# A change to a kernel

A Trainium2 kernel in raw Bass. Each change is traced through the code before it is run; then its result is given, and at the end why.

## The inputs

From the reference program:

~~~python
kernel_name = 'mk_conv_seq_d2_conv_nchw1024_07f928'
~~~

The reference program's inputs, by name, type and shape:

~~~text
x: float32 [2, 1024, 32, 32]
L0_conv_log_A: float32 [32]
L0_conv_w_dt: float32 [32]
L0_conv_b_dt: float32 []
L0_conv_g_ssm: float32 [32, 32]
L0_conv_b_ssm: float32 [32, 32]
L0_conv_g_ffn: float32 [32, 32]
L0_conv_b_ffn: float32 [32, 32]
L0_conv_W1: float32 [1024, 4096]
L0_conv_bb1: float32 [4096]
L0_conv_W2: float32 [4096, 1024]
L0_conv_bb2: float32 [1024]
L1_conv_Wt: float32 [512, 1024]
L1_conv_Wp: float32 [512, 1024]
L1_conv_Wg: float32 [512, 1024]
L1_conv_Wz: float32 [1024, 512]
L1_conv_gn_w: float32 [1024]
L1_conv_gn_b: float32 [1024]
~~~

## The kernel

This version passes the check below. Parts that the changes do not touch are left out, as marked.

~~~python
import math
import concourse.bass as bass
from concourse import mybir
F32 = mybir.dt.float32
F32R = mybir.dt.float32r
ACT = mybir.ActivationFunctionType
ALU = mybir.AluOpType
AX_X = mybir.AxisListType.X
P = 128
HALF = 512
B, S, ED, HID, CP = 2, 1024, 1024, 4096, 512
D = 32
ST, KT = S // P, ED // P
JB = 4
ROUNDS = HID // P // JB
OT = CP // P
RPT = P // D
LN_EPS = 1e-5
GAMMA = 1e-4
ALPHA2 = [(2.0 * GAMMA) ** k / math.factorial(k) * math.exp(-2.0 * GAMMA) for k in range(3)]
W1_SLABS = HID // P
SLABS = 2 * W1_SLABS + 4 * OT
TILES_FF = 2 * W1_SLABS
TILES_GP = TILES_FF + 4 * OT
TILES_T = TILES_GP + 2 * OT
TILES = TILES_T + 2 * ST
ROWS_Y = 1 + ST * ROUNDS
TR_AT = 1
BC_AT = 10
BACK_AT = BC_AT + KT // 2
BACKS = 2 * (2 * ST - BACK_AT)
CONST_DMAS = 1 + 2 * RPT
ACT_NORM = ST // 2
NORMS = 2 * ST - ACT_NORM
X_ACT = ST // 2
C_GS, C_BS, C_GF, C_BF, C_B1, C_GN, C_BN = 0, 8, 16, 24, 32, 64, 72
COLS = 80
def build(nc, x, slabs, w2, cols, bb2, w_dt, log_a, b_dt, consts, spread, out):
    K = 1024
    start = -(-nc.sbuf_base // 64) * 64
    def at(name, offset, shape, dt=F32):
        return nc.alloc_sbuf_tensor_at(name, shape, dt, offset=start + offset)
    acc = [at("acc0", 0, [P, ST, ED]), at("acc1", 32 * K, [P, ST, ED])]
    act_hi = [at("act_hi0", 32 * K, [P, KT, S], F32R), at("act_hi1", 0, [P, KT, S], F32R)]
    act_lo = at("act_lo", 64 * K, [P, KT, S], F32R)
    xe = at("xe", 32 * K, [P, ST, ED])
    hs = at("hs", 64 * K, [P, KT, S])
    hid_hi = at("hid_hi", 96 * K, [P, JB, S], F32R)
    hid_lo = at("hid_lo", 112 * K, [P, JB, S], F32R)
    xn = at("xn", 96 * K, [P, ST, ED])
    gsb = at("gsb", 96 * K, [P, OT, S])
    pg = at("pg", 112 * K, [P, 2, S])
    ppg = at("ppg", 120 * K, [P, S])
    w2_hi = at("w2_hi", 128 * K, [P, JB, ED], F32R)
    w2_lo = at("w2_lo", 144 * K, [P, JB, ED], F32R)
    zsb = at("zsb", 128 * K, [P, ST, ED])
    x_land = [xe, at("x_land1", 128 * K, [P, ST, ED])]
    w1_hi = at("w1_hi", 160 * K, [P, 2, ED], F32R)
    w1_lo = at("w1_lo", 168 * K, [P, 2, ED], F32R)
    raw = at("raw", 176 * K, [P, 2, ED])
    part = at("part", 184 * K, [P, 4, HALF])
    dec = at("dec", 184 * K, [P, 2, S // 4])
    decay_hi = at("decay_hi", 186 * K, [P, S], F32R)
    decay_lo = at("decay_lo", 192 * K, [P, S], F32R)
    bb2_b = at("bb2_b", 192 * K, [P, ED])
    spread_in = at("spread_in", 128 * K, [P, KT, P])
    spread_s = at("spread_s", 196 * K, [P, KT, P], F32R)
    o = 200 * K
    const_s = at("const_s", o, [P, P + KT * D]); o += 4 * (P + KT * D)
    ones = at("ones", o, [P, P]); o += 4 * P
    dtw = at("dtw", o, [P, KT, D]); o += 4 * KT * D
    col = at("col", o, [P, COLS]); o += 4 * COLS
    wcol = at("wcol", o, [P, 8]); o += 32
    drow = at("drow", o, [P, 8]); o += 32
    st6 = at("st6", o, [P, ST, 2, 6]); o += 48 * ST
    zst = at("zst", o, [P, 2 * ST, 6]); o += 24 * 2 * ST
    mv = at("mv", o, [P, ST, 2]); o += 8 * ST
    ve = at("ve", o, [P, ST]); o += 4 * ST
    rstd = at("rstd", o, [P, ST]); o += 4 * ST
    nmr = at("nmr", o, [P, ST]); o += 4 * ST
    mhalf = at("mhalf", o, [P, 8]); o += 32
    b1g = at("b1g", o, [P, 8]); o += 32
    gsum = at("gsum", o, [P, 2 * OT]); o += 8 * OT
    psum1 = at("psum1", o, [P, 2, OT]); o += 8 * OT
    s3 = at("s3", o, [P, 8]); o += 32
# ... lines 86 to 94 left out
    A = nc.alloc_psum_tensor("A", [P, 4, HALF], F32)
    C = nc.alloc_psum_tensor("C", [P, 4, HALF], F32)
    def pair(t, i):
        return t[:, 2 * (i % 2):2 * (i % 2) + 2, :]
    def flat(ap):
        return ap.rearrange("p a c -> p (a c)")
    sem = {}
    for n in ("const_in", "slab_in0", "slab_in1", "out_done", "ones_ready", "drow_ready", "negA_ready", "dtw_ready",
              "stats", "rows_ready", "ve_ready", "rstd_ready", "norm_ready", "tr_done", "xnT_ready", "dt_done", "xr_in", "spread_in", "tables_in", "bb2_in", "fn_lo", "nmr_ready", "norm_act", "x_norm_act", "xnT_dve", "decay_zero", "decay_hi_ready", "spread_ready", "fn_hi",
              "abs_ready", "relu_ready", "exp_ready", "log_ready", "sp_ready", "decay_ready", "bc_done", "scanned",
              "back_done", "radd_done", "bb2_added", "fn_tr_done", "fn_parts", "fn_split",
              "w_hi_ready", "w_ready", "tileA", "gelu_parts", "hid_split", "tileC", "yadded",
              "x1_hi", "x1_split", "g_ready", "pg_ready", "p_used", "s3_ready", "tot_done", "coef_ready",
              "t_lin", "t_used", "y_parts", "y_split", "z_ready", "z_stats", "zmv_ready", "mu_done", "mu_ready",
              "zw_ready", "var_done", "zve_ready", "zrstd_ready", "zscale_ready", "zbias_ready", "zn_ready",
              "add_dve", "add_pool", "dve_c", "alpha_ready", "b1_ready"):
        sem[n] = nc.alloc_semaphore(n)
    x_in = [nc.alloc_semaphore(f"x_in{i}") for i in range(ST)]
    slab_in = [sem["slab_in0"], sem["slab_in1"]]
    def slab_pos(g, j):
        return 8 * g + (0, 1, 4, 6)[j]
    W2_POS = (2, 3, 5, 7)
    def load_slab(sp, b, pos, slot, src):
        if not (isinstance(pos, int) and pos + SLABS * b < 2):
            sp.wait_ge(sem["w_ready"], pos + SLABS * b - 1)
        sp.dma_start(raw[:, slot, :], src).then_inc(slab_in[slot], 16)
    with nc.Block() as block:
        def adds(b):
            on_pool = [c for c in range(ST) if c % 2 or (b + 1 < B and c == ST - 2)]
            return on_pool, [c for c in range(ST) if c not in on_pool]
        def adds_before(b, who):
            return sum(len(adds(i)[who]) for i in range(b))
        def added(b, c):
            who = 0 if c in adds(b)[0] else 1
            return ("add_pool", "add_dve")[who], adds_before(b, who) + adds(b)[who].index(c) + 1
        def xnT(b, h):
            if b:
                return "xnT_ready", 2 * KT * b - KT // 2 + h + 1
            if h < KT:
                return "xnT_ready", h + 1
            return ("xnT_dve", (h - KT) // 2 + 1) if h % 2 else ("xnT_ready", KT + (h - KT) // 2 + 1)
        @block.sync
        def _(sp):
            def load_x(b, dst, sems, tiles=range(ST)):
                for st in tiles:
                    sp.dma_start(dst[:, st, :], x[b, st * P:(st + 1) * P, :]).then_inc(sems[st % len(sems)], 16)
# ... lines 141 to 147 left out
            def load_bb2(b):
                sp.wait_ge(sem["bc_done"], KT * (b + 1))
                sp.dma_start(bb2_b[:], bb2.partition_broadcast(P)).then_inc(sem["bb2_in"], 16)
            load_bb2(0)
            for b in range(B):
# ... lines 153 to 162 left out
                for m in range(W1_SLABS + 2, W1_SLABS + 4 * OT):
                    load_slab(sp, b, m + W1_SLABS, m % 2, slabs[m])
                    x0 = 2 * (m - W1_SLABS - 3)
                    if b + 1 < B and 0 <= x0 < ST:
                        if x0 == 0:
                            sp.wait_ge(sem["tileC"], ROWS_Y * (b + 1))
# ... lines 169 to 179 left out
            sp.wait_ge(sem["out_done"], 16 * ST * B)
        def fn_cut(i):
            return (slice(None), i % KT, slice(i // KT * HALF, (i // KT + 1) * HALF))
        def fn_bank(i):
            if i < KT:
                return C[:, i % 4, :]
            i = (i - KT) % 6
            return A[:, 2 * i + 1, :] if i < 2 else C[:, i - 2, :]
        @block.gpsimd
        def _(pool):
            pool.memset(ones[:], 1.0).then_inc(sem["ones_ready"], 1)
            pool.memset(mhalf[:], -0.5).then_inc(sem["ones_ready"], 1)
            def low(b, pos, slot, hi, lo):
                pool.wait_ge(sem["w_hi_ready"], SLABS * b + pos + 1)
                nc.gpsimd.tensor_tensor(lo, raw[:, slot, :], hi.bitcast(F32), ALU.subtract).then_inc(sem["w_ready"], 1)
            def low1(b, pos, ring):
                low(b, pos, pos_slot(pos), w1_hi[:, ring, :], w1_lo[:, ring, :])
            def pos_slot(pos):
                return pos % 2
            def inv_std(n, tiles, negative_mean=False, together=1):
                for st in tiles[::together]:
                    c = slice(st, st + together)
                    pool.wait_ge(sem["stats"], n + st + together)
                    nc.gpsimd.tensor_scalar(ve[:, c], mv[:, c, 1], LN_EPS, None, ALU.add).then_inc(sem["ve_ready"], together)
                    pool.wait_ge(sem["ve_ready"], n + st + together)
                    nc.gpsimd.tensor_tensor(rstd[:, c], ve[:, c], mhalf[:, 0:together], ALU.pow)\
                        .then_inc(sem["rstd_ready"], together)
                    if negative_mean and st < ACT_NORM:
                        pool.wait_ge(sem["rstd_ready"], n + st + together)
                        for t in range(st, st + together):
                            nc.gpsimd.tensor_scalar(nmr[:, t:t + 1], mv[:, t, 0:1], rstd[:, t:t + 1], -1.0, ALU.mult, ALU.mult)\
                                .then_inc(sem["nmr_ready"], 1)
            def z_inv_std(b):
                pool.wait_ge(sem["zve_ready"], b + 1)
                nc.gpsimd.tensor_tensor(zw[:, 3:4], zw[:, 2:3], mhalf[:, 0:1], ALU.pow).then_inc(sem["zrstd_ready"], 1)
            def z_adds(b, tiles):
                for c in tiles:
                    pool.wait_ge(sem["zn_ready"], ST * b + c + 1)
                    nc.gpsimd.tensor_tensor(zsb[:, c, :], zsb[:, c, :], acc[b][:, c, :], ALU.add)\
                        .then_inc(sem["add_pool"], 1)
            def clear_decay():
                for part_of in (decay_hi, decay_lo):
                    nc.gpsimd.memset(part_of[:].bitcast(F32), 0.0).then_inc(sem["decay_zero"], 1)
            clear_decay()
            pool.wait_ge(sem["ones_ready"], 2)
            inv_std(0, range(ST), negative_mean=True)
            low1(0, 0, 0)
            low1(0, 1, 1)
            for b in range(B):
                n0 = 2 * ST * b + ST
                if b == 0:
                    inv_std(n0, range(ST), negative_mean=True)
                else:
                    on_pool = adds(b - 1)[0]
                    z_inv_std(b - 1)
                    z_adds(b - 1, on_pool[:2])
                    inv_std(n0, range(ST // 2), negative_mean=True, together=4)
                    z_adds(b - 1, on_pool[2:3])
                    inv_std(n0, range(ST // 2, ST), together=4)
                    z_adds(b - 1, on_pool[3:])
                for i in range(1, 2 * KT, 2):
                    cut = fn_cut(i)
                    pool.wait_ge(sem["fn_hi"], 2 * KT * b + i + 1)
                    nc.gpsimd.tensor_tensor(act_lo[cut], part[:, i % 4, :], act_hi[b][cut].bitcast(F32), ALU.subtract)\
                        .then_inc(sem["fn_lo"], 1)
                with pool.Fori(0, ROUNDS) as g:
                    low(b, 8 * g + 2, 0, w2_hi[:, 0, :], w2_lo[:, 0, :])
                    low(b, 8 * g + 3, 1, w2_hi[:, 1, :], w2_lo[:, 1, :])
                    low(b, 8 * g + 4, 0, w1_hi[:, 0, :], w1_lo[:, 0, :])
                    low(b, 8 * g + 5, 1, w2_hi[:, 2, :], w2_lo[:, 2, :])
                    low(b, 8 * g + 6, 0, w1_hi[:, 1, :], w1_lo[:, 1, :])
                    low(b, 8 * g + 7, 1, w2_hi[:, 3, :], w2_lo[:, 3, :])
                    low(b, 8 * g + 8, 0, w1_hi[:, 0, :], w1_lo[:, 0, :])
                    low(b, 8 * g + 9, 1, w1_hi[:, 1, :], w1_lo[:, 1, :])
                for m in range(W1_SLABS + 2, W1_SLABS + 4 * OT):
                    if b + 1 < B and W1_SLABS + 3 * OT <= m < W1_SLABS + 3 * OT + 2:
                        h = (m - W1_SLABS - 3 * OT) * ST // 2
                        inv_std(2 * ST * (b + 1), range(h, h + ST // 2))
                    if b + 1 < B and m == W1_SLABS + 4 * OT - 2:
                        pool.wait_ge(sem["y_split"], 2 * OT * (b + 1))
                        clear_decay()
                    low1(b, m + W1_SLABS, m % 2)
                if b + 1 < B:
                    low1(b + 1, 0, 0)
                    low1(b + 1, 1, 1)
            z_inv_std(B - 1)
            z_adds(B - 1, adds(B - 1)[0])
        @block.scalar
        def _(act):
            def high(b, pos, loads, slot, dst, free):
                act.wait_ge(slab_in[slot], 16 * loads)
                if free:
                    act.wait_ge(sem[free[0]], free[1])
                nc.scalar.activation(dst, raw[:, slot, :], ACT.Copy).then_inc(sem["w_hi_ready"], 1)
            def high1(b, m):
                pos = m if m < 2 else m + W1_SLABS
                last = m - 2 if m >= 2 else m + W1_SLABS + 4 * OT - 2
                done = 2 * (last + 1) if last < W1_SLABS + 3 * OT else TILES_T + 4 * (last - W1_SLABS - 3 * OT + 1)
                done += TILES * (b if m >= 2 else b - 1)
                high(b, pos, SLABS // 2 * b + pos // 2 + 1, pos % 2, w1_hi[:, m % 2, :], ("tileA", done) if done > 0 else None)
            def transposed(b, h):
                k, n = h % KT, h // KT
                act.wait_ge(sem["tr_done"], 2 * KT * b + h + 1)
                nc.scalar.activation(hs[:, k, n * HALF:(n + 1) * HALF], C[:, h % 3, :], ACT.Identity,
                                     bias=col[:, C_BS + k:C_BS + k + 1], scale=col[:, C_GS + k:C_GS + k + 1])\
                    .then_inc(sem["xnT_ready"], 1)
            def z_norm(b):
                act.wait_ge(sem["zbias_ready"], b + 1)
                for c in range(ST):
                    nc.scalar.activation(zsb[:, c, :], zsb[:, c, :], ACT.Identity, bias=zbias[:, c:c + 1],
                                         scale=zscale[:, c:c + 1]).then_inc(sem["zn_ready"], 1)
            act.dma_start(drow[:, 2:3], b_dt.partition_broadcast(P)).then_inc(sem["const_in"], 16)
            for q in range(RPT):
# ... lines 293 to 308 left out
            def decays(b):
                act.wait_ge(sem["abs_ready"], b + 1)
                nc.scalar.activation(dec[:, 0, :], dec[:, 0, :], ACT.Exp).then_inc(sem["exp_ready"], 1)
                act.wait_ge(sem["exp_ready"], b + 1)
                nc.scalar.activation(dec[:, 0, :], dec[:, 0, :], ACT.Ln, bias=ones[:, 0:1]).then_inc(sem["log_ready"], 1)
                act.wait_ge(sem["sp_ready"], b + 1)
                nc.scalar.activation(dec[:, 0, :], dec[:, 1, :], ACT.Exp, scale=drow[:, 3:4])
                act.wait_ge(sem["decay_zero"], 2 * (b + 1))
                for j in range(4):
                    q = slice(j * D, (j + 1) * D)
                    nc.scalar.activation(decay_hi[q, j * S // 4:(j + 1) * S // 4], dec[q, 1, :], ACT.Exp, scale=drow[q, 3:4])\
                        .then_inc(sem["decay_hi_ready"], 1)
# ... lines 321 to 323 left out
            for b in range(B):
# ... lines 325 to 330 left out
                for i in range(2 * KT):
                    k = i % KT
                    act.wait_ge(sem["fn_tr_done"], 2 * KT * b + i + 1)
                    if i >= 4:
                        act.wait_ge(sem["fn_lo" if i % 2 else "fn_split"], KT * b + (i - 4) // 2 + 1)
                    nc.scalar.activation(part[:, i % 4, :], fn_bank(i), ACT.Identity, bias=col[:, C_BF + k:C_BF + k + 1],
                                         scale=col[:, C_GF + k:C_GF + k + 1]).then_inc(sem["fn_parts"], 1)
                if b:
                    act.wait_ge(sem["out_done"], 16 * ST * b)
                act.wait_ge(sem["fn_split"], KT * (b + 1))
                act.wait_ge(sem["fn_lo"], KT * (b + 1))
                def gelus(g, j):
                    for n in range(2):
                        i = 2 * j + n
                        u = TILES_FF * b + 8 * g + i
                        act.wait_ge(sem["tileA"], TILES * b + 8 * g + (3 if isinstance(g, int) and i == 1 else i + 1))
                        if not isinstance(u, int) or u >= 4:
                            act.wait_ge(sem["hid_split"], u - 3)
                        nc.scalar.activation(part[:, i % 4, :], A[:, i % 4, :], ACT.Gelu, bias=b1g[:, j:j + 1])
                        nc.scalar.activation(hid_hi[:, j, n * HALF:(n + 1) * HALF], A[:, i % 4, :], ACT.Gelu,
                                             bias=b1g[:, j:j + 1]).then_inc(sem["gelu_parts"], 1)
                def ff_round(g):
                    n0 = SLABS // 2 * b + 4 * g + 2
                    u0 = TILES * b + 8 * g
                    last = ("tileC", ROWS_Y * b + ST * g + 1)
                    high(b, 8 * g + 2, n0, 0, w2_hi[:, 0, :], last)
                    high(b, 8 * g + 3, n0, 1, w2_hi[:, 1, :], None)
                    act.wait_ge(sem["b1_ready"], ROUNDS * b + g + 1)
                    gelus(g, 0)
                    high(b, 8 * g + 4, n0 + 1, 0, w1_hi[:, 0, :], ("tileA", u0 + (3 if isinstance(g, int) else 2)))
                    high(b, 8 * g + 5, n0 + 1, 1, w2_hi[:, 2, :], None)
                    gelus(g, 1)
                    high(b, 8 * g + 6, n0 + 2, 0, w1_hi[:, 1, :], ("tileA", u0 + 4))
                    high(b, 8 * g + 7, n0 + 2, 1, w2_hi[:, 3, :], None)
                    gelus(g, 2)
                    gelus(g, 3)
                    high(b, 8 * g + 8, n0 + 3, 0, w1_hi[:, 0, :], ("tileA", u0 + 6))
                    high(b, 8 * g + 9, n0 + 3, 1, w1_hi[:, 1, :], ("tileA", u0 + 8))
                ff_round(0)
                with act.Fori(1, ROUNDS) as g:
# ... lines 371 to 382 left out
                for i in range(2 * OT):
                    act.wait_ge(sem["t_used"], 2 * OT * b + i + 1)
                    nc.scalar.activation(part[:, i % 4, :], part[:, i % 4, :], ACT.Identity, bias=coef[:, 0:1])\
                        .then_inc(sem["y_parts"], 1)
# ... lines 387 to 391 left out
                for i in range(2 * ST):
                    act.wait_ge(sem["tileA"], TILES * b + TILES_T + i + 1)
                    if b + 1 < B and i % 2 == 0:
                        act.wait_ge(sem["norm_ready"], NORMS * (b + 1) - X_ACT + i // 2 + 1)
                    nc.scalar.activation(zsb[:, i // 2, (i % 2) * HALF:(i % 2 + 1) * HALF], A[:, i % 4, :], ACT.Copy)\
                        .then_inc(sem["z_ready"], 1)
                    if b + 1 < B and TR_AT <= i < TR_AT + KT:
                        transposed(b + 1, 2 * (i - TR_AT))
                        transposed(b + 1, 2 * (i - TR_AT) + 1)
                    if b + 1 < B and i == TR_AT + KT - 1:
                        decays(b + 1)
                    if i % 4 == 3 and i < 8:
                        high1(b, W1_SLABS + 3 * OT + 2 + i // 4)
                    elif i == 11 and b + 1 < B:
                        high1(b + 1, 0)
                if b + 1 < B:
# ... lines 408 to 410 left out
        def _(dve):
            chain = [0]
            def link(ins):
                chain[0] += 1
                ins.then_inc(sem["dve_c"], 1)
                dve.wait_ge(sem["dve_c"], chain[0])
# ... lines 417 to 419 left out
            def normalise(n, st, src, dst):
                dve.wait_ge(sem["rstd_ready"], n + st + 1)
                nc.vector.tensor_scalar(dst[:, st, :], src[:, st, :], mv[:, st, 0:1], rstd[:, st:st + 1],
                                        ALU.subtract, ALU.mult).then_inc(sem["norm_ready"], 1)
            def split_part(i, name, v, dst):
                dve.wait_ge(sem[name], v)
                return nc.vector.tensor_tensor(dst[0], part[:, i % 4, :], dst[1].bitcast(F32), ALU.subtract)
            def minus_abs(b):
                dve.wait_ge(sem["dt_done"], b + 1)
                V = C[:, 3, 0:S // 4]
                nc.vector.tensor_scalar(dec[:, 0, :], V, drow[:, 2:3], 0.0, ALU.add, ALU.min)
                nc.vector.tensor_scalar(dec[:, 1, :], V, drow[:, 2:3], 0.0, ALU.add, ALU.max).then_inc(sem["relu_ready"], 1)
                dve.wait_ge(sem["relu_ready"], b + 1)
                nc.vector.tensor_tensor(dec[:, 0, :], dec[:, 0, :], dec[:, 1, :], ALU.subtract).then_inc(sem["abs_ready"], 1)
            def tile_stats(n, st, src):
                for h in range(2):
                    i = nc.vector.bn_stats(st6[:, st, h, :], src[:, st, h * HALF:(h + 1) * HALF])
                i.then_inc(sem["rows_ready"], 1)
            def tile_mv(n, st):
                dve.wait_ge(sem["rows_ready"], n + st + 1)
                nc.vector.bn_aggr(mv[:, st, :], st6[:, st, :, :].rearrange("p a c -> p (a c)")).then_inc(sem["stats"], 1)
            def x_stats(b, st):
                dve.wait_ge(x_in[st], 16 * (b + 1))
                tile_stats(2 * ST * b, st, x_land[b])
                if st:
                    tile_mv(2 * ST * b, st - 1)
            def z_add(b, c):
                dve.wait_ge(sem["zn_ready"], ST * b + c + 1)
                nc.vector.tensor_tensor(zsb[:, c, :], zsb[:, c, :], acc[b][:, c, :], ALU.add).then_inc(sem["add_dve"], 1)
            for st in range(ST):
# ... lines 450 to 452 left out
                if st == ST - 2:
                    dve.wait_ge(sem["tables_in"], 32)
                    dve.wait_ge(sem["const_in"], 16 * CONST_DMAS)
                    nc.vector.tensor_scalar(dtw[:], mask, wcol[:, 0:1], None, ALU.mult).then_inc(sem["dtw_ready"], 1)
            tile_mv(0, ST - 1)
            for st in range(ST - 2, ST):
# ... lines 459 to 466 left out
            def softplus(b):
                dve.wait_ge(sem["log_ready"], b + 1)
                nc.vector.tensor_tensor(dec[:, 1, :], dec[:, 1, :], dec[:, 0, :], ALU.add).then_inc(sem["sp_ready"], 1)
            def decay_split(b):
                dve.wait_ge(sem["decay_zero"], 2 * (b + 1))
                for j in range(4):
                    cut = (slice(j * D, (j + 1) * D), slice(j * S // 4, (j + 1) * S // 4))
                    dve.wait_ge(sem["decay_hi_ready"], 4 * b + j + 1)
                    nc.vector.tensor_tensor(decay_lo[cut], dec[cut[0], 0, :], decay_hi[cut].bitcast(F32), ALU.subtract)\
                        .then_inc(sem["decay_ready"], 1)
# ... lines 477 to 480 left out
            def scan(b, k):
                dve.wait_ge(sem["bc_done"], KT * b + k + 1)
                nc.vector.tensor_tensor_scan(hs[:, k, :], flat(pair(C if b else A, k)), hs[:, k, :], 0.0, ALU.mult, ALU.add)\
                    .then_inc(sem["scanned"], 1)
            def residual(b, k):
                if k == 0:
                    dve.wait_ge(sem["xr_in"], 16 * ST * (b + 1))
                dve.wait_ge(sem["back_done"], KT * b + k + 1)
                c = slice(k * P, (k + 1) * P)
                nc.vector.tensor_tensor(acc[b][:, :, c], flat(pair(C, k)).rearrange("p (s c) -> p s c", s=ST),
                                        acc[b][:, :, c], ALU.add).then_inc(sem["radd_done"], 1)
            for b in range(B):
                n0 = 2 * ST * b
                if b == 0:
                    for k in range(KT + 1):
                        if k < KT:
                            scan(0, k)
                        if k:
                            residual(0, k - 1)
                else:
                    for k in range(BACKS + 2, KT):
                        residual(b, k)
                dve.wait_ge(sem["radd_done"], KT * (b + 1))
                def ln_stats(st):
                    tile_stats(n0 + ST, st, acc[b])
                    if st:
                        tile_mv(n0 + ST, st - 1)
                def fn_part(i):
                    if i < 2 * KT:
                        if b and i < KT:
                            name, v = added(b - 1, i)
                            dve.wait_ge(sem[name], v)
                        dve.wait_ge(sem["fn_parts"], 2 * KT * b + i + 1)
                        nc.vector.tensor_copy(act_hi[b][fn_cut(i)], part[:, i % 4, :]).then_inc(sem["fn_hi"], 1)
                    if i % 2:
                        h = i - 1
                        split_part(h, "fn_hi", 2 * KT * b + h + 1, (act_lo[fn_cut(h)], act_hi[b][fn_cut(h)]))\
                            .then_inc(sem["fn_split"], 1)
                for st in range(ST):
                    ln_stats(st)
                tile_mv(n0 + ST, ST - 1)
                if b:
                    for c in adds(b - 1)[1]:
                        z_add(b - 1, c)
                for i in range(2 * KT):
                    fn_part(i)
                    if i < ST - ACT_NORM:
                        normalise(n0 + ST, ACT_NORM + i, acc[b], xn)
                dve.wait_ge(sem["norm_act"], ACT_NORM * (b + 1))
                def hid_parts(g):
                    for i in range(2 * JB):
                        cut = (slice(None), i // 2, slice((i % 2) * HALF, (i % 2 + 1) * HALF))
                        split_part(i, "gelu_parts", TILES_FF * b + 8 * g + i + 1, (hid_lo[cut], hid_hi[cut]))\
                            .then_inc(sem["hid_split"], 1)
                def round_bias(g):
                    nc.vector.tensor_scalar(b1g[:, 0:JB], col[:, bass.ds(C_B1 + JB * g, JB)], 0.0, None, ALU.add)\
                        .then_inc(sem["b1_ready"], 1)
                round_bias(0)
                def add_y(g, st):
                    dve.wait_ge(sem["tileC"], ROWS_Y * b + ST * g + st + 2)
                    nc.vector.tensor_tensor(acc[b][:, st, :], flat(pair(C, st)), acc[b][:, st, :], ALU.add)\
                        .then_inc(sem["yadded"], 1)
                def x1_part(st):
                    dve.wait_ge(sem["x1_hi"], ST * b + st + 1)
                    nc.vector.tensor_tensor(act_lo[:, st, :], acc[b][:, st, :], act_hi[b][:, st, :].bitcast(F32), ALU.subtract)\
                        .then_inc(sem["x1_split"], 1)
# ... lines 547 to 581 left out
                for i in range(2 * OT + 1):
                    if i < 2 * OT:
# ... lines 584 to 589 left out
                        nc.vector.tensor_tensor(part[:, i % 4, :], A[:, i % 4, :], part[:, i % 4, :], ALU.mult)\
                            .then_inc(sem["t_used"], 1)
                    if i:
                        h = i - 1
                        cut = (slice(None), h // 2, slice((h % 2) * HALF, (h % 2 + 1) * HALF))
                        split_part(h, "y_parts", 2 * (2 * OT * b + i), (hid_lo[cut], hid_hi[cut])).then_inc(sem["y_split"], 1)
                    if b + 1 < B and i < ST:
                        x_stats(b + 1, i)
                if b + 1 < B:
                    n1 = 2 * ST * (b + 1)
                    tile_mv(n1, ST - 1)
                    dve.wait_ge(sem["tileA"], TILES * b + TILES_T)
                    for st in range(ST // 2):
                        normalise(n1, st, x_land[b + 1], xe)
                for i in range(2 * ST):
                    dve.wait_ge(sem["z_ready"], 2 * ST * b + i + 1)
                    nc.vector.bn_stats(zst[:, i, :], zsb[:, i // 2, (i % 2) * HALF:(i % 2 + 1) * HALF])\
                        .then_inc(sem["z_stats"], 1)
                    if b + 1 < B:
                        if i == 0:
                            for st in range(ST // 2, ST):
                                normalise(n1, st, x_land[b + 1], xe)
                        elif i == TR_AT + KT - 1:
                            minus_abs(b + 1)
                            softplus(b + 1)
                            decay_split(b + 1)
                        elif i >= BACK_AT:
                            residual(b + 1, 2 * (i - BACK_AT))
                            residual(b + 1, 2 * (i - BACK_AT) + 1)
                        elif i >= BC_AT:
                            scan(b + 1, 2 * (i - BC_AT))
                            scan(b + 1, 2 * (i - BC_AT) + 1)
                dve.wait_ge(sem["z_stats"], 2 * ST * (b + 1))
                nc.vector.bn_aggr(zmv[:, 0:2], zst[:].rearrange("p a c -> p (a c)")).then_inc(sem["zmv_ready"], 1)
                dve.wait_ge(sem["zmv_ready"], b + 1)
                if b + 1 < B:
                    residual(b + 1, BACKS)
                dve.wait_ge(sem["mu_done"], b + 1)
                link(nc.vector.tensor_scalar(zmv[:, 2:3], A[:, 3, 0:1], 1.0 / P, None, ALU.mult))
                link(nc.vector.tensor_tensor(zmv[:, 3:4], zmv[:, 0:1], zmv[:, 2:3], ALU.subtract))
                link(nc.vector.tensor_tensor(zmv[:, 4:5], zmv[:, 3:4], zmv[:, 3:4], ALU.mult))
                nc.vector.tensor_tensor(zw[:, 0:1], zmv[:, 4:5], zmv[:, 1:2], ALU.add).then_inc(sem["zw_ready"], 1)
                if b + 1 < B:
                    residual(b + 1, BACKS + 1)
                dve.wait_ge(sem["var_done"], b + 1)
                nc.vector.tensor_scalar(zw[:, 2:3], A[:, 3, 8:9], 1.0 / P, LN_EPS, ALU.mult, ALU.add)\
                    .then_inc(sem["zve_ready"], 1)
                dve.wait_ge(sem["zrstd_ready"], b + 1)
                nc.vector.tensor_scalar(zscale[:], col[:, C_GN:C_GN + ST], zw[:, 3:4], None, ALU.mult)\
                    .then_inc(sem["zscale_ready"], 1)
                dve.wait_ge(sem["zscale_ready"], b + 1)
                link(nc.vector.tensor_scalar(zbias[:], zscale[:], zmv[:, 2:3], -1.0, ALU.mult, ALU.mult))
                nc.vector.tensor_tensor(zbias[:], zbias[:], col[:, C_BN:C_BN + ST], ALU.add).then_inc(sem["zbias_ready"], 1)
            for c in adds(B - 1)[1]:
                z_add(B - 1, c)
        @block.tensor
        def _(pe):
            def three(dst, hi, lo, rhs_hi, rhs_lo, first, last):
                nc.tensor.matmul(dst, hi, rhs_hi, start=first, stop=False)
                nc.tensor.matmul(dst, hi, rhs_lo, start=False, stop=False)
                return nc.tensor.matmul(dst, lo, rhs_hi, start=False, stop=last)
            def slab_tile(bank, ring, n, off=0, kn=KT, width=P, before=None):
                for k in range(kn):
                    if before:
                        before(k)
                    c = slice(k * width + off, k * width + off + P)
                    r = slice(n * HALF, (n + 1) * HALF)
                    last = three(A[:, bank, :], w1_hi[:, ring, c], w1_lo[:, ring, c], act_hi[b][:, k, r], act_lo[:, k, r],
                                 k == 0, k == kn - 1)
                return last.then_inc(sem["tileA"], 1)
            pe.wait_ge(sem["tables_in"], 32)
            pe.wait_ge(sem["ones_ready"], 2)
            def transpose_x(b, h):
                k, n = h % KT, h // KT
                if k == 0 and b == 0 and n == 0:
                    pe.wait_ge(sem["x_norm_act"], X_ACT)
                elif k == 0:
                    pe.wait_ge(sem["norm_ready"], NORMS * b - X_ACT + ST // 2 * (n + 1))
                if h >= 3:
                    name, v = xnT(b, h - 3)
                    pe.wait_ge(sem[name], v)
                for q in range(ST // 2):
                    i = nc.tensor.transpose(C[:, h % 3, q * P:(q + 1) * P],
                                            xe[:, n * ST // 2 + q, k * P:(k + 1) * P], ident)
                i.then_inc(sem["tr_done"], 1)
            def rows_dt(b, h):
                k, n = h % KT, h // KT
                name, v = xnT(b, h)
                pe.wait_ge(sem[name], v)
                for j in (2 * n, 2 * n + 1):
                    i = nc.tensor.matmul(C[j * D:(j + 1) * D, 3, 0:S // 4], dtw[:, k, :],
                                         hs[:, k, j * S // 4:(j + 1) * S // 4], start=k == 0, stop=k == KT - 1)
                if h == 2 * KT - 1:
                    i.then_inc(sem["dt_done"], 1)
            for h in range(2 * KT):
                transpose_x(0, h)
                if h == 2:
                    pe.wait_ge(sem["dtw_ready"], 1)
                if h >= 2:
                    rows_dt(0, h - 2)
            rows_dt(0, 2 * KT - 2)
            rows_dt(0, 2 * KT - 1)
            pe.wait_ge(sem["spread_ready"], 1)
            def spread_decay(b, k):
                if k >= 2:
                    pe.wait_ge(sem["scanned"], KT * b + k - 1)
                for n in range(2):
                    for low, decay in enumerate((decay_hi, decay_lo)):
                        i = nc.tensor.matmul(pair(C if b else A, k)[:, n, :], spread_s[:, k, :],
                                             decay[:, n * HALF:(n + 1) * HALF], start=not low, stop=low == 1)
                i.then_inc(sem["bc_done"], 1)
            def scan_back(b, k):
                pe.wait_ge(sem["scanned"], KT * b + k + 1)
                if k >= 2:
                    pe.wait_ge(sem["radd_done"], KT * b + k - 1)
                dst = flat(pair(C, k))
                for st in range(ST):
                    i = nc.tensor.transpose(dst[:, st * P:(st + 1) * P], hs[:, k, st * P:(st + 1) * P], ident)
                i.then_inc(sem["back_done"], 1)
            pe.wait_ge(sem["decay_ready"], 4)
            for k in range(KT + 1):
                if k < KT:
                    spread_decay(0, k)
                if k:
                    scan_back(0, k - 1)
            for b in range(B):
                if b:
                    for k in range(BACKS + 2, KT):
                        scan_back(b, k)
                def transpose_fn(i):
                    n, k = i // KT, i % KT
                    if k == 0 and n == 0:
                        pe.wait_ge(sem["norm_act"], ACT_NORM * (b + 1))
                    elif k == 0:
                        pe.wait_ge(sem["norm_ready"], NORMS * (b + 1) - X_ACT)
                    if 4 <= i < KT:
                        pe.wait_ge(sem["fn_parts"], 2 * KT * b + i - 3)
                    elif i >= KT + 2:
                        pe.wait_ge(sem["fn_parts"], 2 * KT * b + i - 5)
                    for q in range(ST // 2):
                        ins = nc.tensor.transpose(fn_bank(i)[:, q * P:(q + 1) * P],
                                                  xn[:, n * ST // 2 + q, k * P:(k + 1) * P], ident)
                        if i == 0 and q == 0:
                            ins.then_inc(sem["tileC"], 1)
                    ins.then_inc(sem["fn_tr_done"], 1)
                pe.wait_ge(sem["radd_done"], KT * (b + 1))
                for i in range(KT):
                    transpose_fn(i)
                def ff_round(g):
                    for i in (0, 2, 1, 3, 4, 5, 6, 7) if isinstance(g, int) else range(2 * JB):
                        j, n = i // 2, i % 2
                        if n == 0:
                            pe.wait_ge(sem["w_ready"], SLABS * b + slab_pos(g, j) + 1)
                        if not isinstance(g, int) or i >= 4:
                            pe.wait_ge(sem["gelu_parts"], TILES_FF * b + 8 * g + i - 3)
                        if isinstance(g, int) and i == 1:
                            pe.wait_ge(sem["fn_split"], KT * (b + 1))
                            pe.wait_ge(sem["fn_lo"], KT * (b + 1))
                        slab_tile(i % 4, j % 2, n, before=feature_tile if isinstance(g, int) and i == 0 else None)
                    for st in range(ST):
                        v = ST * ROUNDS * b + ST * g + st
                        if not isinstance(v, int) or v >= 2:
                            pe.wait_ge(sem["yadded"], v - 1)
                        for j in range(JB):
                            if st == 0:
                                pe.wait_ge(sem["w_ready"], SLABS * b + 8 * g + W2_POS[j] + 1)
                                pe.wait_ge(sem["hid_split"], TILES_FF * b + 8 * g + 2 * j + 2)
                            s = slice(st * P, (st + 1) * P)
                            for n in range(2):
                                r = slice(n * HALF, (n + 1) * HALF)
                                ins = three(pair(C, st)[:, n, :], hid_hi[:, j, s], hid_lo[:, j, s], w2_hi[:, j, r],
                                            w2_lo[:, j, r], j == 0, j == JB - 1)
                        ins.then_inc(sem["tileC"], 1)
                def feature_tile(k):
                    transpose_fn(KT + k)
                    pe.wait_ge(sem["fn_lo" if k % 2 else "fn_split"], KT * b + k // 2 + 1)
                ff_round(0)
                with pe.Fori(1, ROUNDS) as g:
                    ff_round(g)
                def gp_tiles(o):
                    for w in range(2):
                        pe.wait_ge(sem["w_ready"], SLABS * b + 2 * W1_SLABS + 2 * o + w + 1)
                        if isinstance(o, int):
                            pe.wait_ge(sem["gelu_parts"], TILES_FF * (b + 1))
                        elif w == 0:
                            pe.wait_ge(sem["g_ready"], 2 * OT * b + 2 * o)
                        else:
                            pe.wait_ge(sem["p_used"], OT * b + o)
                        for n in range(2):
                            for k in range(KT):
                                if isinstance(o, int) and w == 0 and n == 0:
                                    pe.wait_ge(sem["x1_split"], ST * b + k + 1)
                                c = slice(k * P, (k + 1) * P)
                                r = slice(n * HALF, (n + 1) * HALF)
                                ins = three(A[:, 2 * w + n, :], w1_hi[:, w, c], w1_lo[:, w, c], act_hi[b][:, k, r],
                                            act_lo[:, k, r], k == 0, k == KT - 1)
                            ins.then_inc(sem["tileA"], 1)
                gp_tiles(0)
                with pe.Fori(1, OT) as o:
                    gp_tiles(o)
                def t_tile(o, i):
                    if i % 2 == 0:
                        pe.wait_ge(sem["w_ready"], SLABS * b + 2 * W1_SLABS + 2 * OT + o + 1)
                    slab_tile(i % 4, (i // 2) % 2, i % 2)
                pe.wait_ge(sem["g_ready"], 2 * OT * (b + 1))
                for i in range(2):
                    t_tile(0, i)
                pe.wait_ge(sem["s3_ready"], b + 1)
                nc.tensor.matmul(C[:, 0, 0:3], ones[:], s3[:, 0:3], start=True, stop=True).then_inc(sem["tot_done"], 1)
                pe.wait_ge(sem["p_used"], OT * (b + 1))
                for i in range(2, 2 * OT):
                    if i >= 4:
                        pe.wait_ge(sem["t_used"], 2 * OT * b + i - 3)
                    t_tile(i // 2, i)
                pe.wait_ge(sem["t_used"], 2 * OT * (b + 1))
                for i in range(2 * ST):
                    q, sub, n = i // 4, (i // 2) % 2, i % 2
                    if i % 4 == 0:
                        pe.wait_ge(sem["w_ready"], SLABS * b + 2 * W1_SLABS + 3 * OT + q + 1)
                    if i >= 4:
                        pe.wait_ge(sem["z_ready"], 2 * ST * b + i - 3)
                    for k in range(OT):
                        if i < 2:
                            pe.wait_ge(sem["y_split"], 2 * OT * b + 2 * k + n + 1)
                        c = slice(k * 2 * P + sub * P, k * 2 * P + (sub + 1) * P)
                        r = slice(n * HALF, (n + 1) * HALF)
                        ins = three(A[:, i % 4, :], w1_hi[:, q % 2, c], w1_lo[:, q % 2, c], hid_hi[:, k, r],
                                    hid_lo[:, k, r], k == 0, k == OT - 1)
                    ins.then_inc(sem["tileA"], 1)
                    if b + 1 < B and TR_AT <= i < TR_AT + KT:
                        for h in (2 * (i - TR_AT), 2 * (i - TR_AT) + 1):
                            transpose_x(b + 1, h)
                            if h >= 2:
                                rows_dt(b + 1, h - 2)
                    if b + 1 < B and i == TR_AT + KT - 1:
                        rows_dt(b + 1, 2 * KT - 2)
                        rows_dt(b + 1, 2 * KT - 1)
                    if b + 1 < B and i >= BACK_AT:
                        if i == BACK_AT:
                            pe.wait_ge(sem["scanned"], KT * (b + 2))
                        scan_back(b + 1, 2 * (i - BACK_AT))
                        scan_back(b + 1, 2 * (i - BACK_AT) + 1)
                    elif b + 1 < B and i >= BC_AT:
                        if i == BC_AT:
                            pe.wait_ge(sem["decay_ready"], 4 * (b + 2))
                        spread_decay(b + 1, 2 * (i - BC_AT))
                        spread_decay(b + 1, 2 * (i - BC_AT) + 1)
                if b + 1 < B:
                    scan_back(b + 1, BACKS)
                    scan_back(b + 1, BACKS + 1)
                pe.wait_ge(sem["zmv_ready"], b + 1)
                nc.tensor.matmul(A[:, 3, 0:2], ones[:], zmv[:, 0:2], start=True, stop=True).then_inc(sem["mu_done"], 1)
                pe.wait_ge(sem["zw_ready"], b + 1)
                nc.tensor.matmul(A[:, 3, 8:9], ones[:], zw[:, 0:1], start=True, stop=True).then_inc(sem["var_done"], 1)
def kernel(**inputs):
    import numpy as np
    import concourse.bacc as bacc
    from concourse.bass_utils import run_bass_kernel_spmd
    v = {k: np.asarray(a) for k, a in inputs.items()}
    def slab(wt, width):
        r, c = wt.shape
        return wt.reshape(r // P, P, c // width, width).transpose(2, 1, 0, 3).reshape(c // width, P, r // P * width)
    wt, wp, wg, wz = (v["L1_conv_" + n].T for n in ("Wt", "Wp", "Wg", "Wz"))
    gp = np.stack([slab(wg, P), slab(wp, P)], axis=1).reshape(2 * OT, P, ED)
    by_tile = lambda a: a.reshape(-1, P).T
    eye = np.eye(P, dtype=np.float32)
    row_of = (np.arange(ED) // D)
    onehot = (row_of[:, None] == np.arange(D)[None, :]).astype(np.float32)
    arrays = {
        "x": v["x"].reshape(B, S, ED),
        "slabs": np.concatenate([slab(v["L0_conv_W1"], P), gp, slab(wt, P), slab(wz, 2 * P)], axis=0),
        "w2": v["L0_conv_W2"].reshape(W1_SLABS, P, ED),
        "cols": np.concatenate([by_tile(v[n].reshape(-1)) for n in (
            "L0_conv_g_ssm", "L0_conv_b_ssm", "L0_conv_g_ffn", "L0_conv_b_ffn", "L0_conv_bb1",
            "L1_conv_gn_w", "L1_conv_gn_b")], axis=1),
        "bb2": v["L0_conv_bb2"].reshape(ED),
# ... lines 866 to 873 left out
    args = [nc.dram_tensor(k, a.shape, mybir.dt.from_np(a.dtype), kind="ExternalInput").ap() for k, a in arrays.items()]
    out = nc.dram_tensor("out", (B, S, ED), F32, kind="ExternalOutput").ap()
# ... lines 876 to 879 left out
~~~

## The check

Each version is built for the chip and then run in the instruction-level simulator with its race detector on. The run must end, and the outputs must be finite and agree with the reference within bounds. A version can fail by a data race, a semaphore race, a deadlock, NaN or inf, wrong values, a read of memory that it has not written, or a refusal by the build. The simulator fills memory that was never written with NaN and refuses most reads of bytes that still belong to an earlier tile.

## Change 1, to the kernel above

~~~diff
--- before.py
+++ after.py
@@ -26,7 +26,7 @@
 TILES = TILES_T + 2 * ST
 ROWS_Y = 1 + ST * ROUNDS
 TR_AT = 1
-BC_AT = 10
+BC_AT = 11
 BACK_AT = BC_AT + KT // 2
 BACKS = 2 * (2 * ST - BACK_AT)
 CONST_DMAS = 1 + 2 * RPT
@@ -233,7 +233,7 @@
                     on_pool = adds(b - 1)[0]
                     z_inv_std(b - 1)
                     z_adds(b - 1, on_pool[:2])
-                    inv_std(n0, range(ST // 2), negative_mean=True, together=4)
+                    inv_std(n0, range(ST // 2), negative_mean=True, together=2)
                     z_adds(b - 1, on_pool[2:3])
                     inv_std(n0, range(ST // 2, ST), together=4)
                     z_adds(b - 1, on_pool[3:])
@@ -651,7 +651,7 @@
             def slab_tile(bank, ring, n, off=0, kn=KT, width=P, before=None):
                 for k in range(kn):
                     if before:
-                        before(k)
+                        before(n, k)
                     c = slice(k * width + off, k * width + off + P)
                     r = slice(n * HALF, (n + 1) * HALF)
                     last = three(A[:, bank, :], w1_hi[:, ring, c], w1_lo[:, ring, c], act_hi[b][:, k, r], act_lo[:, k, r],
@@ -742,10 +742,10 @@
                             pe.wait_ge(sem["w_ready"], SLABS * b + slab_pos(g, j) + 1)
                         if not isinstance(g, int) or i >= 4:
                             pe.wait_ge(sem["gelu_parts"], TILES_FF * b + 8 * g + i - 3)
-                        if isinstance(g, int) and i == 1:
-                            pe.wait_ge(sem["fn_split"], KT * (b + 1))
-                            pe.wait_ge(sem["fn_lo"], KT * (b + 1))
-                        slab_tile(i % 4, j % 2, n, before=feature_tile if isinstance(g, int) and i == 0 else None)
+                        if isinstance(g, int) and i == 2:
+                            transpose_fn(2 * KT - 2)
+                            transpose_fn(2 * KT - 1)
+                        slab_tile(i % 4, j % 2, n, before=feature_tile if isinstance(g, int) and i < 2 else None)
                     for st in range(ST):
                         v = ST * ROUNDS * b + ST * g + st
                         if not isinstance(v, int) or v >= 2:
@@ -760,9 +760,10 @@
                                 ins = three(pair(C, st)[:, n, :], hid_hi[:, j, s], hid_lo[:, j, s], w2_hi[:, j, r],
                                             w2_lo[:, j, r], j == 0, j == JB - 1)
                         ins.then_inc(sem["tileC"], 1)
-                def feature_tile(k):
-                    transpose_fn(KT + k)
-                    pe.wait_ge(sem["fn_lo" if k % 2 else "fn_split"], KT * b + k // 2 + 1)
+                def feature_tile(n, k):
+                    pe.wait_ge(sem["fn_lo" if k % 2 else "fn_split"], KT * b + KT // 2 * n + k // 2 + 1)
+                    if n == 0 and k >= 2:
+                        transpose_fn(KT + k - 2)
                 ff_round(0)
                 with pe.Fori(1, ROUNDS) as g:
                     ff_round(g)
@@ -801,12 +802,13 @@
                     if i >= 4:
                         pe.wait_ge(sem["t_used"], 2 * OT * b + i - 3)
                     t_tile(i // 2, i)
-                pe.wait_ge(sem["t_used"], 2 * OT * (b + 1))
                 for i in range(2 * ST):
                     q, sub, n = i // 4, (i // 2) % 2, i % 2
                     if i % 4 == 0:
                         pe.wait_ge(sem["w_ready"], SLABS * b + 2 * W1_SLABS + 3 * OT + q + 1)
-                    if i >= 4:
+                    if i < 4:
+                        pe.wait_ge(sem["t_used"], 2 * OT * (b + 1) - 3 + i)
+                    else:
                         pe.wait_ge(sem["z_ready"], 2 * ST * b + i - 3)
                     for k in range(OT):
                         if i < 2:
~~~

### Trace

1. The diff, hunk by hunk.
 - `BC_AT = 11`: BACK_AT becomes 15 and BACKS becomes 2. It moves the batch-1 spread, scan, scan_back and residual steps (C banks, `bc_done`, `scanned`, `back_done`, `radd_done`).
 - Pool `inv_std(..., together=2)`: touches `ve`, `rstd`, `mhalf[:, 0:2]`, `nmr` and their counts.
 - `slab_tile` calls `before(n, k)`.
 - `ff_round(0)`: the full `fn_split`/`fn_lo` wait at i == 1 goes. `transpose_fn(14)` and `transpose_fn(15)` are issued before tile 2, and tiles 0 and 1 both get `feature_tile`.
 - `feature_tile(n, k)`: waits first, then for n == 0 and k >= 2 issues `transpose_fn(KT + k - 2)`.
 - z tiles: one full `t_used` wait becomes a wait per tile for i < 4 (A banks 0 to 3).

2. BC_AT, with ST = KT = 8. Spreads k = 0..7 run at i = 11..14, and scan_back 0 and 1 at i = 15. Scan_back 2 and 3 follow the loop, and `range(BACKS + 2, KT)` = 4..7 runs in the next batch. DVE mirrors this: scans at 11..14, residuals 0 and 1 at 15, 2 and 3 around the mean steps, then 4..7. Every k occurs once on both sides.

3. Does the later schedule make a cycle? At i = 15 PE waits `scanned` for all eight scans. Scans 6 and 7 run at DVE i = 14 after z_ready 15, which needs tile 14, already issued. Scan_back(2) needs radd 1, and residual 0 runs at DVE i = 15 after z_ready 16, whose tile 15 precedes it on PE. Residual(2) needs back_done 3, issued by PE before its wait on `zmv_ready`. Scan_back(3) needs radd 2, from residual 1. Scan_back(4) needs radd 3, scan_back(5) radd 4, and residual 3 is issued before DVE waits for `var_done`. No cycle appears. The SP lines around `load_bb2` for batch 1 are left out and carry no weight here.

4. Could moved scan_backs meet new data in `hs` or C? `hs` shares bytes with `act_lo`, which is written only after `fn_parts`. Those need transposes that follow `pe.wait_ge(sem["radd_done"], KT * (b + 1))`. That wait covers all eight residuals, so the bytes are free.

5. `together=2`: tiles 0 and 2, slices 0:2 and 2:4. The waits are stats n+2 and n+4, `ve_ready` n+2 and n+4, then `rstd_ready` likewise, with increments of 2. `mhalf` is 8 wide and `nmr` still gains four increments. The totals match the old single step of 4.

6. z tiles: i = 0..3 wait `t_used` 8(b+1) - 3 + i, thus 5, 6, 7, 8 for b = 0. Bank i was last filled by T tile 4 + i, whose consumer is increment 5 + i. Each bank is therefore free before its z tile. The hidden operands keep their own `y_split` waits (up to 7 for tile 0, 8 for tile 1).

7. Counts in `feature_tile`. Feature index i = 8n + k; even ones raise `fn_split` from DVE, odd ones `fn_lo` from Pool. For n = 0, k = 0..7 the counts are 1,1,2,2,3,3,4,4; for n = 1 they are 5,5,6,6,7,7,8,8. Each equals the increment that publishes that feature's `act_lo`, and `fn_hi` was waited on before it. The right operands are ready. Tile 2 uses only n = 0 features, all covered by tile 0.

8. Do the new transposes hang? Transposes 8..13 come at k = 2..7 of tile 0, and 14 and 15 before tile 2. Transpose 8 needs `norm_ready` 8(for b = 0), whose last increments come among DVE parts 0..3, fed by transposes 0..7 already issued. Transpose 14 waits `fn_parts` 9 and 15 waits 10, from transposes 8 and 9. All are reachable.

9. Banks of those transposes. `i = (i - KT) % 6` and `A[:, 2 * i + 1, :] if i < 2`: 8 lands in A bank 1, 9 in A bank 3, 10..13 in C banks 0..3, 14 in A bank 1 again, and 15 in A bank 3 again. The reuse against 8 and 9 is closed by `fn_parts` 9 and 10.

10. PE tile order is 0, 2, 1, 3. Tile 1 calls `slab_tile(1, 0, 1, ...)`, so it writes A bank 1, and its first matmul has start=True. Does anything order that write after ACT reads transpose 14 out of A bank 1? That read is `nc.scalar.activation(part[:, 14 % 4, :], fn_bank(14), ...)`, which raises `fn_parts` to 15.

11. Before tile 1's k = 0 matmuls PE waits only `fn_split >= KT*b + 4 + 0 + 1` = 5 (b = 0). Fifth `fn_split` is h = 8, issued by DVE in `fn_part(9)`, which has waited `fn_parts` 10. So ACT is known only to have passed feature 9. ACT's own read of feature 14 waits `fn_split` (14-4)//2+1 = 6, an increment later than the one that releases PE. The `w_ready` wait is for n == 0 only, and the `gelu_parts` wait needs i >= 4 in this round.

12. Follow on: k = 1 waits `fn_lo` 5, k = 2 `fn_split` 6, k = 4 `fn_split` 7. Only k = 6 waits `fn_split` 8, which is h = 14 and proves the read. Matmuls for k = 0..5 have already written the whole of bank 1 by then. The removed pair of waits to `KT * (b + 1)` had covered this. Tile 2's 24 matmuls take time on PE, yet they wait on nothing from ACT, so duration alone separates the accesses. The Trainium skill's PSUM page says two engines on one bank and quadrant collide, without arbitration or stall.

13. Bank 3: tile 3 follows tile 1, whose k = 7 wait is `fn_lo` 8, feature 15. That places ACT's read of A bank 3 before tile 3, so this bank is closed.

14. Gelu side: tile 1 is third in order, and `gelus(0, 0)` waits tileA 3 for i == 1. ACT issues all 16 feature activations before the gelus, so its queue adds no hang.

15. Weighing: the BC_AT move, the Pool grouping and the `t_used` staging close. The unordered pair is ACT's read of feature 14 from A bank 1 against PE's first matmuls of tile 1 into that bank, in both batches. It holds whatever the timing, because no semaphore path connects them. If timing went badly, wrong values or a stalled result could follow, but the missing order should be met first. The forecast is a data race.

Verdict before the run: it fails with a data race (chance of passing: 6 in 100).

### Result

The version failed with a data race.

~~~text
PsumBankConflict: PSUM bank conflict (core 0): PE WRITE(A) and the earlier Activation READ(A) both use PSUM bank 1, partitions 0-31, and nothing orders them: the earlier instruction is Activation instruction #55 and engine PE is only synchronized with Activation instructions through #50.
Prior Instruction I-845 : ACT Activation wait:S[fn_split]>=6 out=[dt.float32@part_69_set+1024:[[2048, 128], [1, 512]]] in=[dt.float32@A_set+512:[[2048, 128], [1, 512]], dt.float32@col_79_set+30:[[80, 128], [1, 1]], dt.float32@col_79_set+22:[[80, 128], [1, 1]], 0] func=ActivationFunctionType.Identity  update:S[fn_parts]++1
Current Instruction I-2921 :  PE Matmult wait:S[fn_split]>=5 out=[dt.float32@A_set+512:[[2048, 128], [1, 512]]] in=[dt.float32r@act_hi0_51_set+512:[[8192, 128], [1, 512]], dt.float32r@w1_hi_66_set:[[2048, 128], [1, 128]]] start_tensor_calc=True stop_tensor_calc=False tile_size=(128, 128) tile_position=(0, 0) 
~~~

## Trying a fix

Steps 10 to 12 found this fault. Activation #55 is the feature 14 read, known by `fn_split` >= 6 and column `C_GF` + 6 = 22; its `fn_parts` becomes 15. PE, at `fn_split` >= 5, knows Activation only through #50 when tile 1 overwrites A bank 1. A wait for that read is missing.

~~~diff
--- before.py
+++ after.py
@@ -746,4 +746,6 @@
                             transpose_fn(2 * KT - 2)
                             transpose_fn(2 * KT - 1)
+                        if isinstance(g, int) and i == 1:
+                            pe.wait_ge(sem["fn_parts"], 2 * KT * b + 2 * KT - 1)
                         slab_tile(i % 4, j % 2, n, before=feature_tile if isinstance(g, int) and i < 2 else None)
                     for st in range(ST):
~~~

Tile 1 now starts after `fn_parts` 15, or 31 in batch 1, which is raised by the bank 1 read. All sixteen transposes precede tile 2, and the activations precede the gelus, so no cycle appears. Tile 3 is covered by tile 1's `fn_lo` 8 wait, or 16 in batch 1. The remaining risk is a batch 1 fault hidden so far, such as the later `BC_AT` steps meeting the left-out SP lines; that seems small. Chance of passing: 90 in 100.

The patched version passed the check.

The run confirms that the new wait closes the missing order and that no further fault shows in the simulator; the patched version was not run on a chip. It cures the fault. Feature 14's activation itself waits for `fn_split` 6, and feature 13's before it for `fn_lo` 5, so in batch 0 tile 1's own waits for k = 0 to 2 are already met and its early start on feature 8 is given up. The `BC_AT`, Pool and `t_used` hunks were not tested alone.

## Why change 1 failed

The deciding rule is that two engines on one PSUM bank and quadrant need an order. The Trainium skill's PSUM page states it. By that page an overlap on a chip raises `PSUM_COLLISION` and can return wrong data. A late read would also find tile 1's sums (not run).

Before the change, PE waited at i == 1 for `fn_split` and `fn_lo` at `KT * (b + 1)`. That pair covered every read of the feature banks.

The trace in hindsight. The forecast was right, and steps 9 to 11 decided it: bank 1 is reused, and tile 1's first wait proves ACT only through feature 9.

Step 12 overstates with "they wait on nothing from ACT". Tile 2 first waits for `w_ready` >= 2 in batch 0, which Pool raises only after ACT's `w_hi_ready`; that still does not cover feature 14.

Step 15's "a stalled result could follow" does not hold for a collision. By the PSUM page the hardware does not stall, and the run ends with status 1004.

Step 15's "in both batches" follows from the code, while the message shows one pair, in batch 0 since it names `act_hi0`. The patched version keeps the `BC_AT` move, the Pool grouping and the `t_used` staging, so the doubts about them are settled for the simulator only.

To carry over. When a broad wait is split into per-step waits and producers are issued later, as transposes 8 to 15 are here, check for each PSUM bank reused that the waits on PE up to the first overwriting matmul, its own or earlier ones, cover the last read of that bank, not just the matmul's operands.
